# A change to a kernel

A Trainium2 kernel in Tile for eight cores. Each change is traced through the code before it is run; then its result is given, and at the end why.

## The inputs

From the reference program:

~~~python
kernel_name = 'mk_prb_d1_jaxref_r8_a4b6ab'
~~~

The reference program's inputs, by name, type and shape, before any split over the cores:

~~~text
L0_attn_hidden_states: bfloat16 [4, 256, 256]
L0_attn_w_qkv: bfloat16 [256, 8192]
L0_attn_w_z: bfloat16 [256, 4096]
L0_attn_w_b: bfloat16 [256, 32]
L0_attn_w_a: bfloat16 [256, 32]
L0_attn_w_out: bfloat16 [4096, 256]
L0_attn_conv_w: bfloat16 [8192, 4]
L0_attn_dt_bias: bfloat16 [32]
L0_attn_A_log: bfloat16 [32]
L0_attn_norm_weight: bfloat16 [128]
L0_ffn_router_w: bfloat16 [256, 8]
L0_ffn_w1: bfloat16 [8, 256, 1024]
L0_ffn_w2: bfloat16 [8, 512, 256]
L0_ffn_w_gate: bfloat16 [256, 1024]
L0_ffn_w_up: bfloat16 [256, 1024]
L0_ffn_w_down: bfloat16 [1024, 256]
~~~

## The kernel

This version passes the check below.

~~~python
import numpy as np
import ml_dtypes
import concourse.bass as bass
import concourse.tile as tile
from concourse import mybir
from concourse.kernels.custom_comms import mesh
A = mybir.AluOpType
AF = mybir.ActivationFunctionType
BF = mybir.dt.bfloat16
F32 = mybir.dt.float32
CORES = ("core_a", "core_b", "hbm")
def input_shard_spec():
    return {
        "L0_attn_w_z": (None, CORES),
        "L0_attn_w_b": (None, CORES),
        "L0_attn_w_a": (None, CORES),
        "L0_attn_w_out": (CORES, None),
        "L0_attn_dt_bias": (CORES,),
        "L0_attn_A_log": (CORES,),
        "L0_ffn_w1": (CORES, None, None),
        "L0_ffn_w2": (CORES, None, None),
        "L0_ffn_w_gate": (None, CORES),
        "L0_ffn_w_up": (None, CORES),
        "L0_ffn_w_down": (CORES, None),
    }
def bc(ap, axis, n):
    shape = list(ap.shape)
    shape[axis] = n
    return ap.broadcast_to(shape)
def _consts():
    p = np.arange(128)[:, None]
    f = np.arange(128)[None, :]
    ident = (p == f).astype(np.float32)
    sl = (p > f).astype(np.float32)
    u = (p <= f).astype(np.float32)
    c = np.arange(64)[None, :]
    q = p % 64
    ic = (q == c).astype(np.float32)
    bdn = np.where((c > q) & (c // 32 == q // 32), -1.0, 0.0)
    return np.concatenate([ident, sl, u, ic, bdn], axis=1).astype(ml_dtypes.bfloat16)
def kernel(tc: tile.TileContext, ins: dict, outs: list) -> None:
    nc = tc.nc
    V, S, P, T = nc.vector, nc.scalar, nc.gpsimd, nc.tensor
    out = outs[0]
    g = lambda n: ins["L0_" + n]
    x_in = g("attn_hidden_states")
    groups = [list(range(8))]
    cdram = nc.inline_tensor(_consts(), name="cmasks")
    low_np = (np.arange(8)[None, :] < np.arange(8)[:, None]).astype(ml_dtypes.bfloat16)
    lowdram = nc.inline_tensor(np.ascontiguousarray(low_np), name="lowmask")
    with tc.sbuf_pool(name="sb", bufs=1) as sb, tc.sbuf_pool(name="wk", bufs=2) as wk, \
            tc.psum_pool(name="pa", bufs=2) as pap, tc.psum_pool(name="pg", bufs=4) as pgp, \
            tc.psum_pool(name="pf", bufs=2) as pfp:
        def pa(dtype=F32):
            return pap.tile([128, 512 if dtype == F32 else 1024], dtype, name="pa", tag="pa")
        def pg(dtype=F32):
            return pgp.tile([128, 512 if dtype == F32 else 1024], dtype, name="pg", tag="pg")
        def pf(dtype=F32):
            return pfp.tile([128, 512 if dtype == F32 else 1024], dtype, name="pf", tag="pf")
        turn = [0]
        def evx():
            turn[0] += 1
            return "AADAD"[turn[0] % 5] == "A"
        def evac(e, out, in_):
            (S.copy if e else V.tensor_copy)(out=out, in_=in_)
        act_groups = [[]]
        def grouped(**kw):
            ins_ = S.activation(**kw).ins
            if len(act_groups) > 1:
                for e in act_groups[-2]:
                    tc.add_manual_dep(ins_, e.name, mybir.DependencyInfo(mybir.DependencyClass.NoSync, mybir.DependencyReason.DATA), reason="table order")
            act_groups[-1].append(ins_)
        def expln(**kw):
            grouped(**kw)
        def silu(out, in_):
            grouped(out=out, in_=in_, func=AF.Silu)
        last_wave = [None]
        bank = [0]
        def pw6():
            bank[0] += 1
            return (pa if bank[0] % 3 == 0 else pg)()
        def mmw(*a, **kw):
            last_wave[0] = T.matmul(*a, **kw).ins
        def evacn(e, out, in_):
            if e:
                S.activation(out=out, in_=in_, func=AF.Copy, scale=-1.0)
            else:
                V.tensor_scalar(out=out, in0=in_, scalar1=-1.0, scalar2=None, op0=A.mult)
        kt = lambda ap: ap.rearrange("(k p) c -> p k c", p=128)
        xs = sb.tile([128, 8, 256], BF, name="xs", tag="xs")
        xv = x_in[:, :, :].rearrange("b (h p) d -> p (b h) d", p=128)
        nc.sync.dma_start(out=xs[:, 0:4, :], in_=xv[:, 0:4, :])
        nc.scalar.dma_start(out=xs[:, 4:8, :], in_=xv[:, 4:8, :])
        cm = sb.tile([128, 512], BF, name="cm")
        nc.scalar.dma_start(out=cm[:], in_=cdram[:, :])
        ident, SL, U = cm[:, 0:128], cm[:, 128:256], cm[:, 256:384]
        IC, BDN = cm[:, 384:448], cm[:, 448:512]
        wsm = sb.tile([128, 2, 17], BF, name="wsm")
        dtA = sb.tile([128, 2, 4], BF, name="dtA")
        P.dma_start(out=dtA[:, 0, :], in_=bc(g("attn_dt_bias")[:].rearrange("(o c) -> o c", o=1), 0, 128))
        P.dma_start(out=dtA[:, 1, :], in_=bc(g("attn_A_log")[:].rearrange("(o c) -> o c", o=1), 0, 128))
        nc.sync.dma_start(out=wsm[:, :, 9:13], in_=kt(g("attn_w_a")[:, :]))
        nc.sync.dma_start(out=wsm[:, :, 13:17], in_=kt(g("attn_w_b")[:, :]))
        pid = nc.sync.partition_id()
        wqkv, cwd = g("attn_w_qkv"), g("attn_conv_w")
        wqk = sb.tile([128, 2, 2, 256], BF, name="wqk")
        wv_ = sb.tile([128, 2, 512], BF, name="wv_")
        cw = sb.tile([128, 8, 4], BF, name="cw")
        for q in range(2):
            nc.sync.dma_start(out=wqk[:, :, q, :], in_=kt(wqkv[:, bass.ds(pid * 256 + 2048 * q, 256)]))
        for q in range(2):
            nc.sync.dma_start(out=cw[:, 2 * q:2 * q + 2, :], in_=cwd[bass.ds(pid * 256 + 2048 * q, 256), :].rearrange("(t p) j -> p t j", p=128))
        nc.sync.dma_start(out=wsm[:, :, 0:8], in_=kt(g("ffn_router_w")[:, :]))
        nc.sync.dma_start(out=wsm[:, :, 8:9], in_=kt(g("ffn_router_w")[:, bass.ds(pid, 1)]))
        lowm = sb.tile([128, 8], BF, name="lowm")
        nc.sync.dma_start(out=lowm[:], in_=bc(lowdram[bass.ds(pid, 1), :], 0, 128))
        nc.sync.dma_start(out=wv_[:], in_=kt(wqkv[:, bass.ds(pid * 512 + 4096, 512)]))
        nc.sync.dma_start(out=cw[:, 4:8, :], in_=cwd[bass.ds(pid * 512 + 4096, 512), :].rearrange("(t p) j -> p t j", p=128))
        wz = sb.tile([128, 2, 512], BF, name="wz")
        nc.sync.dma_start(out=wz[:], in_=kt(g("attn_w_z")[:, :]))
        w1 = sb.tile([128, 2, 1024], BF, name="w1")
        nc.sync.dma_start(out=w1[:], in_=g("ffn_w1")[0, :, :].rearrange("(k p) c -> p k c", p=128))
        wga, wup = sb.tile([128, 2, 128], BF, name="wga"), sb.tile([128, 2, 128], BF, name="wup")
        nc.sync.dma_start(out=wga[:], in_=kt(g("ffn_w_gate")[:, :]))
        nc.sync.dma_start(out=wup[:], in_=kt(g("ffn_w_up")[:, :]))
        w2 = sb.tile([128, 4, 256], BF, name="w2")
        nc.sync.dma_start(out=w2[:], in_=g("ffn_w2")[0, :, :].rearrange("(k p) c -> p k c", p=128))
        wdn = sb.tile([128, 256], BF, name="wdn")
        nc.sync.dma_start(out=wdn[:], in_=g("ffn_w_down")[:, :])
        wo = sb.tile([128, 4, 256], BF, name="wo")
        nc.sync.dma_start(out=wo[:], in_=kt(g("attn_w_out")[:, :]))
        nw = sb.tile([128, 1], BF, name="nw")
        nc.sync.dma_start(out=nw[:], in_=g("attn_norm_weight")[:].rearrange("(p o) -> p o", o=1))
        xo = sb.tile([128, 2, 128], BF, name="xo")
        nc.sync.dma_start(out=xo[:], in_=x_in[:, :, :].rearrange("(b e) s d -> b s e d", e=2)[bass.ds(pid // 4, 1), bass.ds(((pid // 2) % 2) * 128, 128), :, bass.ds((pid % 2) * 128, 128)].rearrange("b p e d -> (b p) e d"))
        S.preload_act_table_set("natural_log_exp_and_others")
        ones = sb.tile([128, 128], BF, name="ones")
        V.memset(ones[:], 1.0)
        mhalf = sb.tile([128, 16], F32, name="mhalf")
        V.memset(mhalf[:], -0.5)
        phalf = sb.tile([128, 16], F32, name="phalf")
        V.memset(phalf[:], 0.5)
        mx = sb.tile([128, 8, 4, 260], BF, name="mx")
        V.memset(mx[:, :, :, 0:4], 0.0)
        TTF = [sb.tile([128, 4, 4, 128], BF, name=f"TTF{c}") for c in range(2)]
        warm = pa()
        for _ in range(12):
            T.matmul(warm[:].rearrange("p (h i) -> p h i", h=4), lhsT=ones[:], rhs=bc(ones[:].unsqueeze(1), 1, 4), start=True, stop=True)
        st = sb.tile([128, 8, 6], F32, name="st")
        mv = sb.tile([128, 8, 2], F32, name="mv")
        rstd = sb.tile([128, 8], F32, name="rstd")
        nmr = sb.tile([128, 8], F32, name="nmr")
        epsc = sb.tile([128, 1], F32, name="epsc")
        V.memset(epsc[:], 1e-5)
        xn = sb.tile([128, 8, 256], BF, name="xn", tag="xn")
        xrT = sb.tile([128, 2, 1024], BF, name="xrT", tag="xrT")
        xnT = sb.tile([128, 2, 1024], BF, name="xnT")
        for hf in range(2):
            for k in range(2):
                pt = pg(BF)
                for t in range(4):
                    T.transpose(pt[:, t * 128:(t + 1) * 128], xs[:, hf * 4 + t, k * 128:(k + 1) * 128], ident)
                S.copy(out=xrT[:, k, hf * 512:(hf + 1) * 512], in_=pt[:, 0:512])
        for hf in range(2):
            hs = slice(4 * hf, 4 * hf + 4)
            for t in range(4 * hf, 4 * hf + 4):
                V.bn_stats(out=st[:, t, :], in_=xs[:, t, :])
                V.bn_aggr(out=mv[:, t, :], in_=st[:, t, :])
            expln(out=rstd[:, hs], in_=mv[:, hs, 1], func=AF.Ln, bias=epsc[:])
            expln(out=rstd[:, hs], in_=rstd[:, hs], func=AF.Exp, scale=-0.5)
            V.scalar_tensor_tensor(out=nmr[:, hs], in0=mv[:, hs, 0], scalar=-1.0, in1=rstd[:, hs], op0=A.mult, op1=A.mult)
            for t in range(4 * hf, 4 * hf + 4):
                V.tensor_scalar(out=xn[:, t, :], in0=xs[:, t, :], scalar1=rstd[:, t:t + 1], scalar2=nmr[:, t:t + 1], op0=A.mult, op1=A.add)
            for k in range(2):
                pt = pg(BF)
                for t in range(4):
                    T.transpose(pt[:, t * 128:(t + 1) * 128], xn[:, hf * 4 + t, k * 128:(k + 1) * 128], ident)
                evac(k, xnT[:, k, hf * 512:(hf + 1) * 512], pt[:, 0:512])
        ps = pa()
        for t in range(8):
            for k in range(2):
                T.matmul(ps[:, t * 17:(t + 1) * 17], lhsT=xrT[:, k, t * 128:(t + 1) * 128], rhs=wsm[:, k, :], start=(k == 0), stop=(k == 1))
        cs_ps = pa()
        for k in range(2):
            T.matmul(cs_ps[:, 0:17], lhsT=ones[:], rhs=wsm[:, k, :], start=(k == 0), stop=(k == 1))
        cs = sb.tile([128, 17], F32, name="cs")
        V.tensor_copy(out=cs[:], in_=cs_ps[:, 0:17])
        pj = sb.tile([128, 8, 17], F32, name="pj")
        pj2 = sb.tile([128, 8, 17], F32, name="pj2")
        b8 = lambda ap, n: bc(ap.unsqueeze(2), 2, n)
        V.tensor_tensor(out=pj[:], in0=ps[:, 0:136].rearrange("p (t c) -> p t c", c=17), in1=b8(rstd[:], 17), op=A.mult)
        V.tensor_tensor(out=pj2[:], in0=b8(nmr[:], 17), in1=bc(cs[:].unsqueeze(1), 1, 8), op=A.mult)
        V.tensor_tensor(out=pj[:], in0=pj[:], in1=pj2[:], op=A.add)
        def proj(ct, mk=pf, flip=0):
            w = lambda k: wqk[:, k, ct // 2, (ct % 2) * 128:(ct % 2) * 128 + 128] if ct < 4 else wv_[:, k, (ct - 4) * 128:(ct - 3) * 128]
            for hf in range(2):
                pp = mk()
                for k in range(2):
                    T.matmul(pp[:], lhsT=w(k), rhs=xnT[:, k, hf * 512:(hf + 1) * 512], start=(k == 0), stop=(k == 1))
                evac((hf + flip) % 2, mx[:, ct, 2 * hf:2 * hf + 2, 4:260], pp[:].rearrange("p (b t) -> p b t", b=2))
        for c in range(2):
            P.memset(TTF[c][64:128, :, :, 0:64], 0.0)
        dg = sb.tile([128, 8, 4, 64], BF, name="dg", tag="dg")
        for c in range(8):
            P.tensor_tensor(out=dg[:, c, :, :], in0=bc(IC.unsqueeze(1), 1, 4), in1=bc(cw[:, c, :].unsqueeze(2), 2, 64), op=A.mult)
        for ct in (0, 2, 1, 3):
            proj(ct)
        ab = sb.tile([128, 2, 8, 4], F32, name="ab")
        aa = sb.tile([128, 8, 4], F32, name="aa")
        gg = sb.tile([128, 8, 4], F32, name="gg")
        g16 = sb.tile([128, 8, 4], BF, name="g16")
        lnb = sb.tile([128, 8, 4], BF, name="lnb")
        eA = sb.tile([128, 4], F32, name="eA")
        h8 = lambda ap: bc(ap.unsqueeze(1), 1, 8)
        expln(out=eA[:], in_=dtA[:, 1, :], func=AF.Exp)
        V.tensor_tensor(out=aa[:], in0=pj[:, :, 9:13], in1=h8(dtA[:, 0, :]), op=A.add)
        V.scalar_tensor_tensor(out=ab[:, 0], in0=aa[:], scalar=-1.0, in1=aa[:], op0=A.mult, op1=A.max)
        V.tensor_scalar(out=ab[:, 1], in0=pj[:, :, 13:17], scalar1=-80.0, scalar2=None, op0=A.max)
        expln(out=ab[:], in_=ab[:], func=AF.Exp, scale=-1.0)
        expln(out=ab[:], in_=ab[:], func=AF.Ln, bias=1.0)
        V.scalar_tensor_tensor(out=gg[:], in0=aa[:], scalar=0.0, in1=ab[:, 0], op0=A.max, op1=A.add)
        V.scalar_tensor_tensor(out=gg[:], in0=gg[:], scalar=-1.0, in1=h8(eA[:]), op0=A.mult, op1=A.mult)
        V.tensor_scalar(out=lnb[:], in0=ab[:, 1], scalar1=-1.0, scalar2=None, op0=A.mult)
        V.tensor_copy(out=g16[:], in_=gg[:])
        E = sb.tile([128, 8, 4, 128], BF, name="E")
        NA = sb.tile([128, 8, 4, 128], BF, name="NA")
        E21 = sb.tile([128, 4, 2, 4, 128], BF, name="E21")
        LO, HI = slice(0, 64), slice(64, 128)
        hv2 = (LO, HI)
        GB = sb.tile([128, 2, 4, 2, 64], BF, name="GB")
        gUc = [sb.tile([128, 4, 4, 128], BF, name="gU0", tag="xs"), sb.tile([128, 4, 4, 128], BF, name="gU1", tag="xn")]
        gU = lambda t: gUc[t % 2][:, t // 2]
        def decay(t):
            sg = pa()
            T.matmul(sg[:].rearrange("p (h i) -> p h i", h=4), lhsT=ident, rhs=bc(lnb[:, t, :].unsqueeze(2), 2, 128), start=True, stop=False)
            T.matmul(sg[:], lhsT=SL, rhs=gU(t).rearrange("p h i -> p (h i)"), start=False, stop=True)
            expln(out=E[:, t], in_=sg[:].rearrange("p (h i) -> p h i", h=4), func=AF.Exp)
        def decay21(b):
            sg = pa()
            T.matmul(sg[:].rearrange("p (h i) -> p h i", h=4), lhsT=SL, rhs=bc(g16[:, 2 * b, :].unsqueeze(2), 2, 128), start=True, stop=False)
            T.matmul(sg[:].rearrange("p (h i) -> p h i", h=4), lhsT=ident, rhs=bc(lnb[:, 2 * b, :].unsqueeze(2), 2, 128), start=False, stop=False)
            T.matmul(sg[:], lhsT=ones[:], rhs=gU(2 * b + 1).rearrange("p h i -> p (h i)"), start=False, stop=True)
            expln(out=E21[:, b, 0], in_=sg[:].rearrange("p (h i) -> p h i", h=4), func=AF.Exp)
        xnR = sb.tile([128, 2, 1024], BF, name="xnR")
        def route():
            rt1 = sb.tile([128, 8, 8], F32, name="rt1")
            rt2 = sb.tile([128, 8, 8], F32, name="rt2")
            own = bc(pj[:, :, 8:9], 2, 8)
            V.tensor_tensor(out=rt1[:], in0=pj[:, :, 0:8], in1=own, op=A.is_equal)
            V.tensor_tensor(out=rt1[:], in0=rt1[:], in1=h8(lowm[:]), op=A.mult)
            V.tensor_tensor(out=rt2[:], in0=pj[:, :, 0:8], in1=own, op=A.is_gt)
            V.tensor_tensor(out=rt1[:], in0=rt1[:], in1=rt2[:], op=A.add)
            rank = sb.tile([128, 8], F32, name="rank")
            V.tensor_reduce(out=rank[:], in_=rt1[:], axis=mybir.AxisListType.X, op=A.add)
            den = sb.tile([128, 8], F32, name="den")
            V.tensor_scalar(out=den[:], in0=d2[:, :, 0], scalar1=1.0, scalar2=None, op0=A.add)
            V.reciprocal(out=den[:], in_=den[:])
            V.scalar_tensor_tensor(out=rank[:], in0=rank[:], scalar=1.5, in1=d2[:, :, 1], op0=A.is_lt, op1=A.mult)
            V.tensor_tensor(out=rw[:], in0=rank[:], in1=den[:], op=A.mult)
            rwb = sb.tile([128, 1024], BF, name="rwb")
            for hf in range(2):
                pw = pf()
                for t in range(4):
                    T.matmul(pw[:, t * 128:(t + 1) * 128], lhsT=bc(rw[:, 4 * hf + t:4 * hf + t + 1], 1, 128), rhs=ident, start=True, stop=True)
                S.copy(out=rwb[:, hf * 512:(hf + 1) * 512], in_=pw[:])
                for k in range(2):
                    P.tensor_tensor(out=xnR[:, k, hf * 512:(hf + 1) * 512], in0=xnT[:, k, hf * 512:(hf + 1) * 512], in1=rwb[:, hf * 512:(hf + 1) * 512], op=A.mult)
        rw = sb.tile([128, 8], BF, name="rw")
        m8 = sb.tile([128, 8, 8], F32, name="m8")
        for t in range(8):
            V.max(out=m8[:, t, :], in_=pj[:, t, 0:8])
        d2 = sb.tile([128, 8, 2], F32, name="d2")
        V.tensor_tensor(out=d2[:, :, 0], in0=m8[:, :, 1], in1=m8[:, :, 0], op=A.subtract)
        V.tensor_tensor(out=d2[:, :, 1], in0=pj[:, :, 8], in1=m8[:, :, 0], op=A.subtract)
        expln(out=d2[:], in_=d2[:], func=AF.Exp)
        route()
        act_groups.append([])
        KQ = sb.tile([128, 2, 2, 2, 512], BF, name="KQ", tag="KQ")
        sq = sb.tile([128, 2, 2, 2, 512], BF, name="sq", tag="sq")
        def conv_kq(kh, kq):
                ct = (1 - kq) * 2 + kh
                pc = [pg(), pg()]
                for j in range(4):
                    for a in range(2):
                        for th in range(2):
                            T.matmul(pc[a][hv2[th], :].rearrange("p (b t) -> p b t", b=2), lhsT=dg[hv2[a], ct, j, :], rhs=mx[hv2[a], ct, 2 * th:2 * th + 2, 1 + j:257 + j], start=(j == 0), stop=(j == 3), tile_position=(64 * a, 64 * th))
                for a in range(2):
                    silu(out=KQ[:, kh, kq, a, :], in_=pc[a][:])
                V.tensor_tensor(out=sq[:, kh, kq], in0=KQ[:, kh, kq], in1=KQ[:, kh, kq], op=A.mult)
        with tc.high_priority(offset=120):
            for kh in range(2):
                for kq in range(2):
                    conv_kq(kh, kq)
        pss = [pg(), pg()]
        for kh in range(2):
            for kq in range(2):
                for bl in range(2):
                    for c in range(2):
                        col = ((bl * 2 + c) * 2 + kh) * 2 + kq
                        o = bl * 256 + c * 128
                        for a in range(2):
                            for th in range(2):
                                T.matmul(pss[th][:, col:col + 1], lhsT=sq[hv2[th], kh, kq, a, o:o + 128], rhs=ones[hv2[th], 0:1], start=(a == 0), stop=(a == 1), tile_position=(64 * th, 0))
        ssq = sb.tile([128, 4, 2, 2, 2], F32, name="ssq")
        for th in range(2):
            V.tensor_scalar(out=ssq[:, 2 * th:2 * th + 2].rearrange("p b c k q -> p (b c k q)"), in0=pss[th][:, 0:16], scalar1=1e-6, scalar2=None, op0=A.add)
        rk2 = sb.tile([128, 4, 2, 2], F32, name="rk2")
        V.reciprocal(out=rk2[:], in_=ssq[:, :, :, :, 0])
        rki = sb.tile([128, 4, 2, 2], F32, name="rki")
        rqc = sb.tile([128, 4, 2, 2], F32, name="rqc")
        for t in (1, 5, 3, 7):
            P.tensor_tensor(out=gU(t), in0=bc(U.unsqueeze(1), 1, 4), in1=bc(g16[:, t, :].unsqueeze(2), 2, 128), op=A.mult)
        act_groups.append([])
        G1 = sb.tile([128, 4, 2, 2, 256], BF, name="G1")
        G2 = sb.tile([128, 4, 2, 2, 128], BF, name="G2")
        XTA = [sb.tile([128, 4, 2, 2, 64], BF, name=f"XTA{c}") for c in range(2)]
        def gscale(e, out, in_, sc):
            if e:
                S.activation(out=out, in_=in_, func=AF.Copy, scale=sc)
            else:
                V.tensor_scalar(out=out, in0=in_, scalar1=sc, scalar2=None, op0=A.mult)
        def gram(bl, c):
            n = 256 if c == 0 else 128
            G = G1 if c == 0 else G2
            o = bl * 256 + c * 128
            for kh in range(2):
                pp = [pg(), pg()]
                pv = [p_[:, 0:2 * n].rearrange("p (q t) -> p q t", q=2) for p_ in pp]
                for a in range(2):
                    for th in range(2):
                        T.matmul(pv[th], lhsT=KQ[hv2[th], kh, 0, a, o:o + 128], rhs=KQ[hv2[th], kh, :, a, o:o + n], start=(a == 0), stop=(a == 1), tile_position=(64 * th, 0))
                for th in range(2):
                    b = 2 * th + bl
                    gscale((kh + th) % 2, G[:, b, kh], pv[th], rk2[:, b, c, kh:kh + 1])
            for hv in hv2:
                for b in (bl, bl + 2):
                    V.tensor_tensor(out=GB[hv, c, b], in0=G[hv, b, :, 0, hv], in1=bc(BDN[hv, :].unsqueeze(1), 1, 2), op=A.mult)
        def xta(bl, c):
            for b in (bl, bl + 2):
                for hv in hv2:
                    V.tensor_tensor(out=XTA[c][hv, b], in0=bc(GB[hv, c, b].unsqueeze(2), 2, 2), in1=E[hv, 2 * b + c, :, hv].rearrange("p (s m) j -> p s m j", s=2), op=A.mult)
        km = lambda ap: ap.rearrange("p (k m) i -> p k m i", k=2)
        def np_(t, q, e):
            b, c = t // 2, t % 2
            src = G1[:, b, :, q, 0:128] if c == 0 else G2[:, b, :, q, :]
            if q:
                e.tensor_tensor(out=src, in0=src, in1=bc(U.unsqueeze(1), 1, 2), op=A.mult)
            e.tensor_tensor(out=km((E if q else NA)[:, t]), in0=bc(src.unsqueeze(2), 2, 2), in1=km(E[:, t]), op=A.mult)
        def np21(b):
            for q in (1, 0):
                P.tensor_tensor(out=km(E21[:, b, q]), in0=bc(G1[:, b, :, q:q + 1, 128:256], 2, 2), in1=km(E21[:, b, 0]), op=A.mult)
        vv = sb.tile([128, 8, 4, 128], BF, name="vv")
        vs = vv
        zs = sb.tile([128, 8, 512], BF, name="zs")
        act = sb.tile([128, 5, 1024], BF, name="act")
        def vconv(b):
            pc = [pf(), pf()]
            for c in range(2):
                for h in range(4):
                    o = (c * 4 + h) * 64
                    for j in range(4):
                        for a in range(2):
                            T.matmul(pc[a][:, o:o + 64], lhsT=mx[hv2[a], 4 + h, b, c * 128 + 1 + j:c * 128 + 129 + j], rhs=dg[hv2[a], 4 + h, j, :], start=(j == 0), stop=(j == 3), tile_position=(64 * a, 0))
            for a in range(2):
                silu(out=vv[:, 2 * b:2 * b + 2, :, 64 * a:64 * a + 64], in_=pc[a][:].rearrange("p (c h x) -> p c h x", c=2, h=4))
            for t in (2 * b, 2 * b + 1):
                for kh in range(2):
                    V.tensor_scalar(out=vs[:, t, 2 * kh:2 * kh + 2, :], in0=vv[:, t, 2 * kh:2 * kh + 2, :], scalar1=rki[:, t // 2, t % 2, kh:kh + 1], scalar2=None, op0=A.mult)
        def zproj(t):
            pz = pf()
            for k in range(2):
                T.matmul(pz[:], lhsT=xnT[:, k, t * 128:(t + 1) * 128], rhs=wz[:, k, :], start=(k == 0), stop=(k == 1))
            silu(out=zs[:, t, :], in_=pz[:])
        def glu(i, hf, mk, mk2):
            tk = slice(hf * 512, hf * 512 + 512)
            pgt = mk()
            for k in range(2):
                lw = w1[:, k, i * 128:(i + 1) * 128] if i < 4 else wga[:, k, :]
                m_ = T.matmul(pgt[:], lhsT=lw, rhs=xnT[:, k, tk], start=(k == 0), stop=(k == 1)).ins
                if k == 0 and last_wave[0] is not None:
                    tc.add_manual_dep(m_, last_wave[0].name, mybir.DependencyInfo(mybir.DependencyClass.NoSync, mybir.DependencyReason.DATA), reason="fill behind a wave stage")
            sgl = wk.tile([128, 512], BF, name="sgl", tag="sgl")
            silu(out=sgl[:], in_=pgt[:])
            pu = mk2()
            for k in range(2):
                lw = w1[:, k, 512 + i * 128:512 + (i + 1) * 128] if i < 4 else wup[:, k, :]
                T.matmul(pu[:], lhsT=lw, rhs=(xnR if i < 4 else xnT)[:, k, tk], start=(k == 0), stop=(k == 1))
            V.tensor_tensor(out=act[:, i, tk], in0=pu[:], in1=sgl[:], op=A.mult)
        wos = sb.tile([128, 4, 256], BF, name="wos")
        nwf = sb.tile([128, 1], F32, name="nwf")
        def prep():
            V.tensor_scalar(out=rqc[:], in0=ssq[:, :, :, :, 1], scalar1=1.28e-4, scalar2=None, op0=A.mult)
            V.tensor_copy(out=nwf[:], in_=nw[:])
            V.tensor_scalar(out=wos[:], in0=wo[:], scalar1=nwf[:, 0:1], scalar2=None, op0=A.mult)
        def lv0(c, p, st_):
            B0 = st_["B0"]
            ps_ = [pw6(), pw6()]
            pv = [x[:].rearrange("p (b m x) -> p b m x", b=2, m=2) for x in ps_]
            for bi in range(2):
                b = p + 2 * bi
                for i in range(2):
                    for r in range(2):
                        mmw(pv[r][hv2[i], bi, :, 0:64], lhsT=IC[hv2[r], :], rhs=XTA[c][hv2[r], b, i, :, :], start=True, stop=True, tile_position=(64 * r, 64 * i))
                for m in range(2):
                    for i in range(2):
                        for r in range(2):
                            mmw(pv[r][hv2[i], bi, m, 64:128], lhsT=XTA[c][hv2[r], b, i, m, :], rhs=IC[hv2[r], :], start=True, stop=True, tile_position=(64 * r, 64 * i))
            for r in range(2):
                evac(evx(), B0[:, p::2, r], pv[r])
        def lv1(c, b, st_):
            B0, A1 = st_["B0"], st_["A1"]
            ps_ = [pw6(), pw6()]
            pv = [x[:, 0:384].rearrange("p (m x) -> p m x", m=2) for x in ps_]
            tiles = [(i, r) for i in range(2) for r in range(2)]
            go = lambda i, r, o, **kw: mmw(o, start=kw.pop("start", True), stop=True, tile_position=(64 * r, 64 * i), skip_group_check=True, **kw)
            for i, r in tiles:
                go(i, r, pv[r][hv2[i], :, 64:128], lhsT=IC[hv2[r], :], rhs=B0[hv2[r], b, i, :, 0:64])
            for i, r in tiles:
                go(i, r, pv[r][hv2[i], :, 64:128], lhsT=IC[hv2[r], :], rhs=bc(IC[hv2[r], :].unsqueeze(1), 1, 2), start=False)
            for m in range(2):
                for i, r in tiles:
                    go(i, r, pv[r][hv2[i], m, 0:64], lhsT=B0[hv2[r], b, i, m, 64:128], rhs=B0[hv2[r], b, i, m, 0:64])
                for i, r in tiles:
                    go(i, r, pv[r][hv2[i], m, 128:192], lhsT=B0[hv2[r], b, i, m, 0:64], rhs=B0[hv2[r], b, i, m, 64:128])
            for r in range(2):
                evac(evx(), A1[:, b, r], pv[r])
        def lvg(c, b, src, dst):
            ps_ = [pw6(), pw6()]
            pv = [x[:, 0:384].rearrange("p (m x) -> p m x", m=2) for x in ps_]
            tiles = [(i, r) for i in range(2) for r in range(2)]
            go = lambda i, r, o, **kw: mmw(o, start=kw.pop("start", True), stop=True, tile_position=(64 * r, 64 * i), skip_group_check=True, **kw)
            for m in range(2):
                for i, r in tiles:
                    s_ = src[hv2[r], b, i, m, :]
                    go(i, r, pv[r][hv2[i], m, 0:128], lhsT=s_[:, 128:192], rhs=s_[:, 0:128])
                for i, r in tiles:
                    s_ = src[hv2[r], b, i, m, :]
                    go(i, r, pv[r][hv2[i], m, 128:192], lhsT=s_[:, 0:64], rhs=s_[:, 128:192])
            for i, r in tiles:
                go(i, r, pv[r][hv2[i], :, 64:128], lhsT=IC[hv2[r], :], rhs=src[hv2[r], b, i, :, 64:128], start=False)
            for r in range(2):
                evac(evx(), dst[:, b, r], pv[r])
        def lv4(c, p, st_):
            A3, B4 = st_["A3"], st_["B4"]
            ps_ = [pw6(), pw6()]
            pv = [x[:].rearrange("p (b m x) -> p b m x", b=2, m=2) for x in ps_]
            tiles = [(i, r) for i in range(2) for r in range(2)]
            go = lambda i, r, o, **kw: mmw(o, start=kw.pop("start", True), stop=True, tile_position=(64 * r, 64 * i), skip_group_check=True, **kw)
            for bi in range(2):
                b = p + 2 * bi
                for m in range(2):
                    for i, r in tiles:
                        s_ = A3[hv2[r], b, i, m, :]
                        go(i, r, pv[r][hv2[i], bi, m, 0:64], lhsT=s_[:, 128:192], rhs=s_[:, 64:128])
                    for i, r in tiles:
                        s_ = A3[hv2[r], b, i, m, :]
                        go(i, r, pv[r][hv2[i], bi, m, 64:128], lhsT=s_[:, 0:64], rhs=s_[:, 128:192])
                for i, r in tiles:
                    go(i, r, pv[r][hv2[i], bi, :, 0:64], lhsT=IC[hv2[r], :], rhs=A3[hv2[r], b, i, :, 64:128], start=False)
                for i, r in tiles:
                    go(i, r, pv[r][hv2[i], bi, :, 64:128], lhsT=IC[hv2[r], :], rhs=bc(IC[hv2[r], :].unsqueeze(1), 1, 2), start=False)
            for r in range(2):
                evac(evx(), B4[:, p::2, r], pv[r])
        def lv5(c, p, st_):
            B4, TS = st_["B4"], st_["TS"]
            ps_ = [pw6(), pw6()]
            pv = [x[:].rearrange("p (b m x) -> p b m x", b=2, m=2) for x in ps_]
            for bi in range(2):
                b = p + 2 * bi
                for m in range(2):
                    for z in range(2):
                        for i in range(2):
                            for r in range(2):
                                tt, xi = B4[hv2[r], b, i, m, 0:64], B4[hv2[r], b, i, m, 64:128]
                                mmw(pv[r][hv2[i], bi, m, 64 * z:64 * z + 64], lhsT=tt if z else xi, rhs=xi if z else tt, start=True, stop=True, tile_position=(64 * r, 64 * i))
            for r in range(2):
                bs, hs = slice(p, 4, 2), slice(2 * r, 2 * r + 2)
                e_ = evx()
                evac(e_, TS[:, bs, hs, :], pv[r][:, :, :, 64:128])
                evac(e_, TTF[c][LO, bs, hs, 0:64], pv[r][LO, :, :, 0:64])
                evac(e_, TTF[c][HI, bs, hs, 64:128], pv[r][HI, :, :, 0:64])
        def mrg1(c, p, st_):
            TS, W = st_["TS"], st_["W"]
            bs = slice(p, 4, 2)
            for a in range(2):
                r0, r1 = slice(64 * a, 64 * a + 32), slice(64 * a + 32, 64 * a + 64)
                ps_ = pw6()
                pv = ps_[:, 0:256].rearrange("p (b h x) -> p b h x", b=2, h=4)
                for bi in range(2):
                    for h in range(4):
                        b = p + 2 * bi
                        mmw(pv[r1, bi, h, :], lhsT=NA[r0, 2 * b + c, h, r1], rhs=TS[r0, b, h, 0:32], start=True, stop=True, tile_position=(64 * a, 64 * a + 32))
                evacn(a, W[r1, bs], pv[r1])
        def mrg2(c, p, st_):
            TS, W = st_["TS"], st_["W"]
            bs = slice(p, 4, 2)
            for a in range(2):
                r0, r1 = slice(64 * a, 64 * a + 32), slice(64 * a + 32, 64 * a + 64)
                ps_ = pw6()
                pv = ps_[:, 0:256].rearrange("p (b h x) -> p b h x", b=2, h=4)
                if a == 0:
                    ps3 = pw6()
                    pv3 = ps3[:, 0:256].rearrange("p (b h x) -> p b h x", b=2, h=4)
                for bi in range(2):
                    for h in range(4):
                        b = p + 2 * bi
                        if a == 0:
                            mmw(pv3[r1, bi, h, :], lhsT=TTF[c][r1, b, h, r1], rhs=W[r1, b, h, :], start=True, stop=True, tile_position=(32, 32))
                        mmw(pv[r0, bi, h, :], lhsT=W[r1, b, h, :], rhs=TTF[c][r1, b, h, r1], start=True, stop=True, tile_position=(64 * a + 32, 64 * a))
                if a == 0:
                    evac(1, TS[r1, bs, :, 0:32], pv3[r1])
                evac(0, TTF[c][r0, bs, :, r1], pv[r0])
        def mrg3(c, p, st_):
            TS, W6 = st_["TS"], st_["W6"]
            ps_ = pw6()
            pv = ps_[:].rearrange("p (b h x) -> p b h x", b=2, h=4)
            for bi in range(2):
                for h in range(4):
                    b = p + 2 * bi
                    mmw(pv[HI, bi, h, :], lhsT=NA[LO, 2 * b + c, h, HI], rhs=TS[LO, b, h, :], start=True, stop=True, tile_position=(0, 64))
            evacn(p, W6[HI, p::2], pv[HI])
        def mrg4(c, p, st_):
            W6 = st_["W6"]
            ps_ = pw6()
            pv = ps_[:].rearrange("p (b h x) -> p b h x", b=2, h=4)
            for bi in range(2):
                for h in range(4):
                    b = p + 2 * bi
                    mmw(pv[LO, bi, h, :], lhsT=W6[HI, b, h, :], rhs=TTF[c][HI, b, h, HI], start=True, stop=True, tile_position=(64, 0))
            evac(1 - p, TTF[c][LO, p::2, :, HI], pv[LO])
        def wave_tiles(c):
            mk = lambda n, sh: sb.tile([128, 4] + sh, BF, name=f"{n}_{c}", tag="sq" if n == "A1" else n)
            return {"B0": mk("B0", [2, 2, 128]), "A1": mk("A1", [2, 2, 192]), "B2": mk("B2", [2, 2, 192]), "A3": mk("A3", [2, 2, 192]),
                    "B4": mk("B4", [2, 2, 128]), "TS": mk(f"TS{c}", [4, 64]), "W": mk(f"W{c}", [4, 32]), "W6": mk(f"W6{c}", [4, 64])}
        def each(f, c, *a):
            return lambda: [f(c, b, *a) for b in ((0, 2, 1, 3) if f in (lv1, lvg) else (0, 1))]
        def stages(c, st_):
            return [each(lv0, c, st_), each(lv1, c, st_), each(lvg, c, st_["A1"], st_["B2"]), each(lvg, c, st_["B2"], st_["A3"])] + \
                [each(f, c, st_) for f in (lv4, lv5, mrg1, mrg2, mrg3, mrg4)]
        part = sb.tile([128, 2, 4, 256], BF, name="part", tag="xrT")
        Y = sb.tile([128, 8, 4, 128], BF, name="Y", tag="KQ")
        R1 = sb.tile([128, 4, 4, 128], BF, name="R1")
        po_, rr_, og_ = {}, {}, {}
        def ysolve(t, mk):
            b, c = t // 2, t % 2
            py = mk()
            rhs = vs[:, t] if c == 0 else R1[:, b]
            for h in range(4):
                T.matmul(py[:, h * 128:(h + 1) * 128], lhsT=TTF[c][:, b, h, :], rhs=rhs[:, h, :], start=True, stop=True)
            evac(b % 2, Y[:, t].rearrange("p h c -> p (h c)"), py[:])
        def cross(b, mk):
            px = mk()
            for h in range(4):
                T.matmul(px[:, h * 128:(h + 1) * 128], lhsT=E21[:, b, 0, h, :], rhs=Y[:, 2 * b, h, :], start=True, stop=True)
            V.tensor_tensor(out=R1[:, b].rearrange("p h c -> p (h c)"), in0=vs[:, 2 * b + 1].rearrange("p h c -> p (h c)"), in1=px[:], op=A.subtract)
        def ocalc(t, mk):
            b, c = t // 2, t % 2
            po = mk()
            po_[t] = po
            for h in range(4):
                hs = slice(h * 128, (h + 1) * 128)
                T.matmul(po[:, hs], lhsT=E[:, t, h, :], rhs=Y[:, t, h, :], start=True, stop=(c == 0))
                if c == 1:
                    T.matmul(po[:, hs], lhsT=E21[:, b, 1, h, :], rhs=Y[:, 2 * b, h, :], start=False, stop=True)
            ss = wk.tile([128, 4], F32, name="ss", tag="ss", bufs=4)
            junk = wk.tile([128, 128], BF, name="junk", tag="junk")
            for h in range(4):
                S.activation(out=junk[:], in_=po[:, h * 128:(h + 1) * 128], func=AF.Square, accum_out=ss[:, h:h + 1])
            rr = wk.tile([128, 2, 2], F32, name="rr", tag="rr", bufs=4)
            V.scalar_tensor_tensor(out=rr[:], in0=ss[:].rearrange("p (k h) -> p k h", k=2), scalar=1.0 / 128, in1=bc(rqc[:, b, c, :].unsqueeze(2), 2, 2), op0=A.mult, op1=A.add)
            r = wk.tile([128, 4], F32, name="r", tag="r", bufs=4)
            P.tensor_tensor(out=r[:], in0=rr[:].rearrange("p k h -> p (k h)"), in1=mhalf[:, 0:4], op=A.pow)
            rr_[t] = r
        def ogate(t):
            og = zs[:, t, :]
            for h in range(4):
                hs = slice(h * 128, (h + 1) * 128)
                V.scalar_tensor_tensor(out=og[:, hs], in0=po_[t][:, hs], scalar=rr_[t][:, h:h + 1], in1=zs[:, t, hs], op0=A.mult, op1=A.mult)
            og_[t] = og
        def oproj(t, mk, mk2):
            pt = mk(BF)
            for h in range(4):
                T.transpose(pt[:, h * 128:(h + 1) * 128], og_[t][:, h * 128:(h + 1) * 128], ident)
            oT = wk.tile([128, 512], BF, name="oT", tag="oT", bufs=2)
            S.copy(out=oT[:], in_=pt[:, 0:512])
            tk = slice(t * 128, (t + 1) * 128)
            pr = mk2()
            for i in range(5):
                T.matmul(pr[:, 0:256], lhsT=act[:, i, tk], rhs=w2[:, i, :] if i < 4 else wdn[:], start=(i == 0), stop=False)
            for h in range(4):
                T.matmul(pr[:, 0:256], lhsT=oT[:, h * 128:(h + 1) * 128], rhs=wos[:, h, :], start=False, stop=(h == 3))
            evac(t % 2, part[:, t // 2 % 2, t // 4 * 2 + t % 2, :], pr[:, 0:256])
        def exchange(e):
            parts = sb.tile([128, 8, 128], BF, name=f"parts{e}")
            every = sb.tile([128, 8, 128], BF, name=f"every{e}")
            fin = sb.tile([128, 128], BF, name=f"fin{e}")
            mesh.tile_mesh_alltoall_device(tc, parts[:], part[:, e].rearrange("p t (s c) -> p (t s) c", s=2), "R p S c -> S p R c", replica_groups=groups)
            pq = pa()
            T.matmul(pq[:, 0:128], lhsT=ident, rhs=xo[:, e, :], start=True, stop=False)
            for r in range(8):
                T.matmul(pq[:, 0:128], lhsT=ident, rhs=parts[:, r, :], start=False, stop=(r == 7))
            V.tensor_copy(out=fin[:], in_=pq[:, 0:128])
            mesh.tile_mesh_allgather_device(tc, every[:], fin[:], "R p c -> S p R c", replica_groups=groups)
            for b2 in range(2):
                (nc.scalar if e and b2 else nc.sync).dma_start(out=out[2 * b2 + e, :, :].rearrange("(c p) d -> p c d", p=128), in_=every[:, 4 * b2:4 * b2 + 4].rearrange("p (c s) x -> p c (s x)", s=2))
        for bl in range(2):
            gram(bl, 0)
        for t in (0, 4, 2, 6):
            for h in range(4):
                V.tensor_scalar(out=gU(t)[:, h, :], in0=U, scalar1=gg[:, t, h:h + 1], scalar2=None, op0=A.mult)
            decay(t)
        for bl in range(2):
            xta(bl, 0)
        sg0 = stages(0, wave_tiles(0))
        sg1 = stages(1, wave_tiles(1))
        sg0[0]()
        sg0[1]()
        for t in (1, 5, 3, 7):
            decay(t)
            decay21(t // 2)
        act_groups.append([])
        for bl in range(2):
            gram(bl, 1)
            xta(bl, 1)
        for t in (0, 4, 2, 6, 1, 5, 3, 7):
            np_(t, 0, P)
        P.tensor_tensor(out=rki[:], in0=ssq[:, :, :, :, 0], in1=phalf[:].rearrange("p (b c k) -> p b c k", b=4, c=2), op=A.pow)
        g_ = lambda i, hf: lambda: glu(i, hf, pf, pf)
        v_ = lambda b: lambda: vconv(b)
        z_ = lambda *ts: lambda: [zproj(t) for t in ts]
        p_ = lambda *hs: lambda: [proj(4 + h, pf, h) for h in hs]
        fill = [[p_(0, 1)], [p_(2, 3)], [z_(0, 1), g_(4, 0)], [z_(4, 5), g_(4, 1)], [z_(2, 3), g_(0, 0)], [z_(6, 7), g_(0, 1)], [v_(0), g_(1, 0)], [v_(2)], [v_(1)], [v_(3), g_(1, 1)]]
        for i in range(2, 12):
            if i < 6 or i > 7:
                sg0[i if i < 6 else i - 2]()
            sg1[i - 2]()
            for f in fill[i - 2]:
                f()
        prep()
        for t in (0, 4, 2, 6, 1, 5, 3, 7):
            np_(t, 1, P)
        for e, late in ((0, [(2, 0), (2, 1)]), (1, [(3, 0), (3, 1)])):
            bs = (e, e + 2)
            for b in bs:
                ysolve(2 * b, pw6)
                np21(b)
            for b in bs:
                cross(b, pw6)
            for b in bs:
                ysolve(2 * b + 1, pw6)
            for c in range(2):
                for b in bs:
                    ocalc(2 * b + c, pw6)
                    ogate(2 * b + c)
            for u in late:
                glu(*u, pf, pf)
        for e in range(2):
            for t in (2 * e, 2 * e + 4, 2 * e + 1, 2 * e + 5):
                oproj(t, pa, pf)
            exchange(e)
~~~

## The check

Each version is built for the chip and then run in the instruction-level simulator with its race detector on. The run must end, and the outputs must be finite and agree with the reference within bounds. A version can fail by a data race, a semaphore race, a deadlock, NaN or inf, wrong values, a read of memory that it has not written, or a refusal by the build. The simulator fills memory that was never written with NaN and refuses most reads of bytes that still belong to an earlier tile. Tile gives a tile its slot at its first write; tiles of one tag take their slots in the order in which the code first writes them, while other ready work may be reordered; a deadlock over slots is found when the kernel is built.

## Change 1, to the kernel above

~~~diff
--- before.py
+++ after.py
@@ -629,10 +629,10 @@
         v_ = lambda b: lambda: vconv(b)
         z_ = lambda *ts: lambda: [zproj(t) for t in ts]
         p_ = lambda *hs: lambda: [proj(4 + h, pf, h) for h in hs]
-        fill = [[p_(0, 1)], [p_(2, 3)], [z_(0, 1), g_(4, 0)], [z_(4, 5), g_(4, 1)], [z_(2, 3), g_(0, 0)], [z_(6, 7), g_(0, 1)], [v_(0), g_(1, 0)], [v_(2)], [v_(1)], [v_(3), g_(1, 1)]]
+        fill = [[p_(0, 1)], [p_(2, 3)], [z_(0, 1), g_(4, 0)], [z_(4, 5), g_(4, 1)], [v_(0)], [v_(2), z_(2, 3)], [v_(1), z_(6, 7)], [v_(3), g_(0, 0)], [g_(0, 1)], [g_(1, 0)], [g_(1, 1)]]
         for i in range(2, 12):
-            if i < 6 or i > 7:
-                sg0[i if i < 6 else i - 2]()
+            if i < 10:
+                sg0[i]()
             sg1[i - 2]()
             for f in fill[i - 2]:
                 f()
~~~

### Trace

1. The diff, hunk by hunk.
 - `fill` is re-cut. It regroups closures over `glu`, `vconv`, `zproj` and `proj`, which touch the `pf` tag, `sgl`, and the tiles `act`, `zs`, `vv`, `mx`.
 - The `sg0` guard is replaced: `if i < 10: sg0[i]()`. This moves wave 0's stages 6 to 9 against wave 1's, touching the tags B0, A1 (`sq`), B2, A3, B4, the tiles TS0, W0, W60, `TTF[0]`, and the `pw6` rotation over `pa` and `pg`.

2. Stage indices. `stages` returns four entries, lv0, lv1, lvg, lvg, plus six, lv4, lv5, mrg1 to mrg4, so ten: 0 to 9. Stages 0 and 1 of `sg0` run before the loop. With `range(2, 12)`, the old guard ran `sg0[2..5]` at i=2..5, nothing at 6 and 7, then `sg0[6..9]` at 8..11. The new guard runs `sg0[2..9]` at i=2..9. Each stage still runs once, in order, and no index reaches 10. `sg1[i - 2]` covers 0 to 9 as before.

3. Does wave 0's earlier merge collide with shared single-slot tags?
 - B0: wave 0 reads it last in `sg0[1]`, before the loop; wave 1 writes it at i=2.
 - A1: `sg0[2]` reads it at i=2; `sg1[1]` writes it at i=3.
 - B2: `sg0[3]` reads it at i=3; `sg1[2]` writes it at i=4.
 - A3: `sg0[4]` reads it at i=4; `sg1[3]` writes it at i=5.
 - B4: `sg0[5]` reads it at i=5; `sg1[4]` writes it at i=6.
 
 In each case the last old reader is coded before the new first write, so slot order is acyclic. TS, W and W6 carry c in their tags through `mk(f"TS{c}", ...)` and its fellows.

4. Merge operands at their new time. `sg0[6]` at i=6 is mrg1, reading `NA` for c=0 and `TS`. `NA` comes from the `np_(t, 0, P)` loop printed before the loop, and `TS` from lv5 at i=5. mrg2 at i=7 reads `W` and `TTF[0]`, mrg3 at i=8 reads the `TS` patched by mrg2, and mrg4 at i=9 reads `W6`. All are written earlier. Each function takes at most two `pw6` tiles and evacuates them, so the changed rotation holds no tile across a call. The shifted `evx` count only swaps ScalarE and VectorE, both of which may read PSUM.

5. Fill contents by trip. The old list has ten entries. The new one, numbered:
 - 0: `p_(0, 1)`
 - 1: `p_(2, 3)`
 - 2: `z_(0, 1), g_(4, 0)`
 - 3: `z_(4, 5), g_(4, 1)`
 - 4: `v_(0)`
 - 5: `v_(2), z_(2, 3)`
 - 6: `v_(1), z_(6, 7)`
 - 7: `v_(3), g_(0, 0)`
 - 8: `g_(0, 1)`
 - 9: `g_(1, 0)`
 - 10: `g_(1, 1)`
 
 That is eleven entries. The consumer is `for f in fill[i - 2]`: i=2 takes 0, i=7 takes 5, and i=11 takes 9. Entry 10 would need i=12, which `range(2, 12)` excludes.

6. Do the moved fills that do run have their inputs? `vconv(0)` at i=6 reads `mx` rows 4 to 7, written by the `proj` calls of entries 0 and 1, and `rki`, written before the loop. All eight `zproj` and all four `vconv` calls run. The manual dependency in `glu` points at an earlier wave matmul, so it makes no cycle.

7. Is `g_(1, 1)` issued anywhere else? The remaining `glu` calls are `late`: (2,0), (2,1), (3,0), (3,1). With entries 2, 3, 7, 8 and 9 the set is 4/0, 4/1, 0/0, 0/1, 1/0, 2/0, 2/1, 3/0, 3/1: nine of the ten. The missing one is the only writer of `act[:, 1, 512:1024]`, through `V.tensor_tensor(out=act[:, i, tk], ...)`. `act` has no memset.

8. Who reads those bytes? `oproj(t)` runs `for i in range(5)` with `lhsT=act[:, i, tk]`. In the final loop at e=0 the order is t=0, 4, 1, 5. At t=0 the columns are 0:128, written. At t=4, i=1, it loads `act[:, 1, 512:640]`, never written. t=5, 6 and 7 repeat this. `act` has its own tag in the one-buffer pool `sb`, so the region is its own, not a neighbour's stale tile, and the simulator's fill there is NaN.

9. Consequence downstream: those values enter the `pr` accumulation, then `part`, the all-to-all and the output. NaN would follow, but the read of unwritten memory comes first and is its cause.

10. Weighing: the wave reordering closes on steps 3 and 4. The dropped eleventh entry is certain on every schedule. The forecast is a read of never-written memory in `oproj(4)`, with NaN spreading behind it as the second reading of the same fault.

Verdict before the run: it reads memory that it has not written, or goes out of bounds (chance of passing: 2 in 100).

### Result

The version read memory that it had not written, or went out of bounds.

~~~text
concourse.bass_interp.WorkerFailure: Worker process crashed during simulation: 1 (exit code 1), 2 (exit code 1), 3 (exit code 1), 4 (exit code 1), 5 (exit code 1), 6 (exit code 1), 7 (exit code 1), 8 (exit code 1)
Worker 1 raised RuntimeError: Attempt to read data for sbuf tensor act_570 (id: 74) accessed memory that's uninitialized
(The other workers' errors are in this exception's `raised`, and on stderr.)
~~~

## Trying a fix

Steps 5, 7 and 8 of the trace found this fault. The message's `act_570` is the tile `act`: the eleventh entry of `fill`, `g_(1, 1)`, is never taken by `range(2, 12)`, so `act[:, 1, 512:1024]` is unwritten when `oproj(4)` loads it. Moving that closure into the tenth entry supplies the write.

~~~diff
--- before.py
+++ after.py
@@ -630,5 +630,5 @@
         z_ = lambda *ts: lambda: [zproj(t) for t in ts]
         p_ = lambda *hs: lambda: [proj(4 + h, pf, h) for h in hs]
-        fill = [[p_(0, 1)], [p_(2, 3)], [z_(0, 1), g_(4, 0)], [z_(4, 5), g_(4, 1)], [v_(0)], [v_(2), z_(2, 3)], [v_(1), z_(6, 7)], [v_(3), g_(0, 0)], [g_(0, 1)], [g_(1, 0)], [g_(1, 1)]]
+        fill = [[p_(0, 1)], [p_(2, 3)], [z_(0, 1), g_(4, 0)], [z_(4, 5), g_(4, 1)], [v_(0)], [v_(2), z_(2, 3)], [v_(1), z_(6, 7)], [v_(3), g_(0, 0)], [g_(0, 1)], [g_(1, 0), g_(1, 1)]]
         for i in range(2, 12):
             if i < 10:
~~~

Ten entries now meet the ten trips, and all ten `glu` calls run before the last loop, so every column of `act` is written. Two calls in one trip rotate through `pf` and `sgl`, whose tiles are consumed inside each call; earlier entries already did as much. The earlier merges of wave 0 keep their order over the shared tags. What remains is a second fault that the crash hid, which looks unlikely. Chance of passing: 92 in 100.

The patched version passed the check.

The pass confirms that the missing call was the fault and that no second one lay behind it in the simulator; the patched version was not run on a chip. The patch cures the fault and gives up no part of the change: wave 0's stages keep their new trips. Adding `(1, 1)` to the first `late` list would also supply the write. The forecast's "earlier entries already did as much" is false for `sgl`: no other entry of `fill` has two `g_` calls, though each `late` list does.

## Why change 1 failed

The rule that decides is in the code: every byte that a matmul reads needs a writer, and here the loop's trips decide which closures run. Before the change `fill` had ten entries for ten trips, and its last, `[v_(3), g_(1, 1)]`, was taken at i=11.

A chip would be harmed too: the matmul would contract whatever bytes lie in that SBUF region into `pr` for tokens of tiles 4 to 7, and nothing later overwrites or masks them (not run).

The trace in hindsight. The right cause was reached. Steps 5 and 7 decided it, and step 8 took it to the first bad read.

Step 9 says NaN "would follow"; no run shows it, because the read was refused first.

The failing version was built and reached the simulator, and a deadlock over slots is found at the build, so step 3's claim of no slot cycle held. That run left step 4, on the moved merge stages, unproved. The patched version keeps wave 0's stages exactly where the change put them and passes, which bears out step 4's conclusion.

Two sentences of step 4 are false. One says that each function takes at most two `pw6` tiles, but `mrg2` takes three, a `ps_` for each `a` and `ps3` for `a == 0`. All three are evacuated within the call, so the slip does not bear on the fault. The other speaks of a shifted `evx` count, but only `lv0`, `lv1`, `lvg`, `lv4` and `lv5` call `evx`. The moved stages `mrg1` to `mrg4` do not, so the count does not shift and no evacuation changes its engine.

Step 1 lists too many tags for the moved stages: stages 6 to 9 of wave 0 touch none of B0, A1, B2, A3 and B4, and the stages that do, 0 to 5, keep their places. The orders that step 3 lists are therefore the same before and after the change.

To carry over. When a schedule list is re-cut beside a loop that indexes it, count its entries against the loop's trips, then check that every slice a later consumer reads still has a writer.
